# A change to a kernel

A Trainium2 kernel in raw Bass for eight cores. Each change is traced through the code before it is run; then its result is given, and at the end why.

## The inputs

From the reference program:

~~~python
kernel_name = 'mk_seq_preln_d1_jaxref_2048_bbcdf7'
def setup_inputs(seed: int = 0):
    np.random.seed(seed)
    _w = jnp.asarray
    def _L0_attn_setup():
        import jax, jax.numpy as jnp
        import numpy as np
        N_HEAD = 16
        N_KV_HEAD = 4
        HEAD_DIM = 128
        N_EMBD = 2048
        ROPE_BASE = 100000.0
        EPS = 1e-06
        MASK_VAL = -10000.0
        def _rope_tables(t, dtype):
            half = HEAD_DIM // 2
            inv_freq = 1.0 / ROPE_BASE ** (jnp.arange(half, dtype=jnp.float32) / half)
            freqs = jnp.arange(t, dtype=jnp.float32)[:, None] * inv_freq[None, :]
            return (jnp.cos(freqs).astype(dtype), jnp.sin(freqs).astype(dtype))
        def _apply_rope(x, cos, sin):
            x1, x2 = jnp.split(x, 2, axis=-1)
            c = cos[None, :, None, :]
            s = sin[None, :, None, :]
            return jnp.concatenate([x1 * c + x2 * s, -x1 * s + x2 * c], axis=-1)
        def _rms_norm(x):
            return x * jax.lax.rsqrt(jnp.mean(jnp.square(x), axis=-1, keepdims=True) + EPS)
        key = jax.random.key(seed)
        ks = jax.random.split(key, 5)
        b, t = (2, 2048)
        std = 0.02
        return {'x': jax.random.normal(ks[0], (b, t, N_EMBD), dtype=jnp.float32), 'wq': jax.random.normal(ks[1], (N_EMBD, N_HEAD * HEAD_DIM), dtype=jnp.float32) * std, 'wk': jax.random.normal(ks[2], (N_EMBD, N_KV_HEAD * HEAD_DIM), dtype=jnp.float32) * std, 'wv': jax.random.normal(ks[3], (N_EMBD, N_KV_HEAD * HEAD_DIM), dtype=jnp.float32) * std, 'wo': jax.random.normal(ks[4], (N_EMBD, N_EMBD), dtype=jnp.float32) * std}
    _L0_attn_in = _L0_attn_setup()
    def _L0_ffn_setup():
        import jax, jax.numpy as jnp
        import numpy as np
        DIM_IN = 2048
        DIM_HIDDEN = 8192
        key = jax.random.key(seed)
        k_x, k_g, k_u, k_d = jax.random.split(key, 4)
        s_in = 1.0 / np.sqrt(DIM_IN)
        s_hid = 1.0 / np.sqrt(DIM_HIDDEN)
        x = jax.random.normal(k_x, (4, 2048, DIM_IN), dtype=jnp.float32)
        w_gate = jax.random.uniform(k_g, (DIM_HIDDEN, DIM_IN), jnp.float32, -s_in, s_in)
        w_up = jax.random.uniform(k_u, (DIM_HIDDEN, DIM_IN), jnp.float32, -s_in, s_in)
        w_down = jax.random.uniform(k_d, (DIM_IN, DIM_HIDDEN), jnp.float32, -s_hid, s_hid)
        return {'x': x, 'w_gate': w_gate, 'w_up': w_up, 'w_down': w_down}
    _L0_ffn_in = _L0_ffn_setup()
    _d = {
        "L0_attn_x": _L0_attn_in["x"],
        "L0_attn_wq": _L0_attn_in["wq"],
        "L0_attn_wk": _L0_attn_in["wk"],
        "L0_attn_wv": _L0_attn_in["wv"],
        "L0_attn_wo": _L0_attn_in["wo"],
        "L0_ffn_w_gate": _L0_ffn_in["w_gate"],
        "L0_ffn_w_up": _L0_ffn_in["w_up"],
        "L0_ffn_w_down": _L0_ffn_in["w_down"],
    }
    _x0 = _d["L0_attn_x"]
    _d["L0_attn_x"] = jax.random.normal(jax.random.fold_in(jax.random.key(seed), 1), (4, 4096, 2048), dtype=_x0.dtype)
    del _x0
    return _d
~~~

## The kernel

This version passes the check below. Parts that the changes do not touch are left out, as marked.

~~~python
import numpy as np
import ml_dtypes
from contextlib import ExitStack
from collections import namedtuple
import concourse.bass as bass
import concourse.mybir as mybir
from concourse.bass_utils import run_bass_kernel_spmd
F32 = mybir.dt.float32
BF16 = mybir.dt.bfloat16
AF = mybir.ActivationFunctionType
ALU = mybir.AluOpType
BF = ml_dtypes.bfloat16
EPS_LN = 1e-5
EPS_RMS = 1e-6
ROPE_BASE = 100000.0
SCALE = float(np.float32(1.0) / np.sqrt(np.float32(128.0)))
B, T, D, NH, NKV, DH = 4, 4096, 2048, 16, 4, 8192
NS = 4
DK = D // 128
HC = DH // 128
NCORE = 2 * B
RING = 6
LEAD = 3
NPROB = 6
# ... lines 25 to 36 left out
def host_inputs(x, wq, wk, wv, wo, wg, wu, wd):
# ... lines 38 to 54 left out
        "eps": np.tile(np.array([[EPS_LN, EPS_RMS, 1.0] + [0.0] * 5], np.float32), (128, 1)),
# ... lines 56 to 62 left out
    for c in range(NCORE):
# ... lines 64 to 69 left out
        m["xo"] = np.ascontiguousarray(
            xT[:, own_tokens(ct)].reshape(DK, 128, NS, 512).transpose(2, 0, 1, 3))
        co, si = cosT[:, order], sinT[:, order]
        m["cs"] = np.ascontiguousarray(
# ... lines 74 to 86 stand in the diff
Unit = namedtuple("Unit", "u kind g a half bank prev num piece")
# ... lines 88 to 94 stand in the diff
        self.units = []
        self.pieces = []
# ... lines 97 to 100 left out
        self.k_of_pair = {}
        self.k_of_step = {}
        self.make_units()
# ... lines 104 to 119 stand in the diff
            num[s] += 1
            if piece is not None:
                self.piece_end[piece] = u
            return u
        def piece(name, i):
            self.pieces.append((name, i))
            self.piece_end.append(None)
            return len(self.pieces) - 1
# ... lines 128 to 159 stand in the diff
            self.q_unit[1, h] = unit("Q", 1, h, 0, w)
            self.q_pair[0, h] = self.q_pair[1, h] = pair("Q01", 0, h)
        self.window_end = [len(self.units)]
# ... lines 163 to 168 stand in the diff
            for h in range(NH):
                self.q_unit[j + 1, h] = unit("Q", j + 1, h, 0, piece("q", h))
# ... lines 171 to 206 left out
    def add(self, *it):
        self.items.append(it)
    def push(self, due, key, fn):
        self.pending.append((due, key, fn))
    def flush(self):
        again = True
        while again:
            again = False
            for i, (due, key, fn) in enumerate(self.pending):
                if due <= self.t:
                    del self.pending[i]
                    fn()
                    again = True
                    break
# ... lines 221 to 227 left out
    def dma(self, ready, us):
        self.td = max(self.td, ready) + us
        return self.td + 2.0
    def act(self, ready, us):
        self.ta = max(self.ta, ready) + us
        return self.ta
    def dve(self, ready, us):
        self.tv = max(self.tv, ready) + us
        return self.tv
# ... lines 237 to 239 left out
    def load_piece(self):
        w = self.loaded
        self.loaded += 1
        self.add("LW", w)
        self.pool(0, 1.0)
        self.at_piece[w] = self.dma(self.t, 4.8)
    def load_x(self, g):
        def one(dk):
            def fn():
                self.add("LX", g, dk)
                self.pool(0, 1.0)
                self.at_x[g] = self.dma(self.t, 2.4)
            return fn
        for dk in range(DK):
# ... lines 254 to 256 left out
        self.at_v[g] = self.dma(self.t, 19.0)
# ... lines 258 to 278 left out
    def force_pair(self, p):
        for q in range(self.pairs_done, p + 1):
            self.force(("sq", q))
            self.force(("rs", q))
            self.force(("rm", q))
    def unit_ready(self, u):
        un = self.units[u]
# ... lines 286 to 290 left out
        if un.kind == "X":
            r = max(r, self.at_x.get(un.g, 1e9))
            if any(k[:2] == ("lx", un.g) for _, k, _ in self.pending):
# ... lines 294 to 300 stand in the diff
        if un.kind == "O":
            r = max(r, self.at_y.get(un.g, 1e9))
        return r
    def before_unit(self, u):
        un = self.units[u]
# ... lines 306 to 308 left out
        if un.kind in "KQV":
# ... lines 310 to 317 left out
    def after_unit(self, u):
        un = self.units[u]
        t = self.t
        if un.kind == "X":
            if un.half == 0 and un.a == 0:
# ... lines 323 to 333 stand in the diff
                self.force_pair(p - 2)
            self.add("ROPE", u)
            self.free[u] = self.dve(t, 2.0)
            self.add("ADD", u)
            due = self.pool(self.tv, 1.2)
            if un.num % 2:
# ... lines 340 to 346 stand in the diff
                    for o in range(NOP):
                        self.add("OLD", o)
# ... lines 349 to 354 stand in the diff
            self.add("OST", u)
            if un.num + NOP < NS * DK:
                self.add("OLD", un.num + NOP)
        while self.loaded < len(self.pieces) and self.piece_end[self.loaded - RING] <= u:
            self.load_piece()
        if un.kind == "Q" and un.a == NH - 1 and un.g in (0, 2, 3):
            self.load_x({0: 2, 2: 3, 3: 4}[un.g])
        if un.kind == "O" and un.a == DK - 1 and un.g < 2:
            self.load_v(un.g + 2)
    def group_stats(self, g):
        t0 = self.ta
        if g == 4:
# ... lines 367 to 370 left out
            def one(dk):
                def fn():
                    self.add("LN", dk)
                    self.dve(0, 2.3)
                    if dk == DK - 1:
                        for i in range(2 * NRAW):
                            self.add("FP", i)
                return fn
# ... lines 379 to 385 stand in the diff
        self.at_r[g] = self.act(self.tv, 2.3)
# ... lines 387 to 396 left out
        for dk in range(DK):
            self.push(t0 + gap * dk, ("cn", g, dk), cn(dk))
    def fill(self, nmm, forced):
        done = 0
        while done < nmm and self.pos < self.limit:
            u = self.pos
            un = self.units[u]
            if self.mm == 0:
                if forced:
                    self.before_unit(u)
                r = self.unit_ready(u)
                if r > self.t:
                    if not forced:
                        return done
                    if r < 1e8:
                        self.t = r
                self.before_unit(u)
            lo = self.mm
            hi = DK if un.kind == "C" else min(DK, lo + min(nmm - done, 8))
            if un.kind == "X" and un.a == 1:
                for i in range(self.xsq, min(DK, hi + 2)):
                    self.add("XSQ", u, i)
                    self.act(0, 0.55)
                    self.xsq = i + 1
            self.add("MM", u, lo, hi)
            self.t += (hi - lo) * (0.03 if un.kind == "C" else MMT)
            done += hi - lo
            self.mm = hi
            if hi == DK:
                self.mm = 0
                self.xsq = 0
                self.pos += 1
                self.after_unit(u)
            self.flush()
        return done
# ... lines 432 to 487 left out
    def run(self):
# ... lines 489 to 492 left out
        self.pos = self.mm = self.xsq = 0
        self.loaded = 0
        self.at_piece, self.at_x, self.at_c, self.at_v, self.at_y, self.at_p = {}, {}, {}, {}, {}, {}
# ... lines 496 to 525 stand in the diff
        n0 = len(self.steps)
        ends = [sum(1 for s in self.steps if s.j <= j) for j in range(NS)]
# ... lines 528 to 551 left out
        for dk in range(DK):
# ... lines 553 to 570 left out
def A(t, off, dims):
    return bass.AP(t, off, [list(d) for d in dims])
class Chain:
    def __init__(self, sem):
        self.sem = sem
        self.n = 0
    def mark(self, instr):
        instr.then_inc(self.sem, 1)
        self.n += 1
def build_program():
    plan = Plan()
    units, steps, pairs, batches = plan.units, plan.steps, plan.pairs, plan.batches
    nc = bass.Bass("TRN2", target_bir_lowering=False)
    dram = {}
    for name, shape, dt in [
        ("xg", [NS, DK, 128, 1024], F32), ("xo", [NS, DK, 128, 512], F32),
        ("wq", [NH, 128, 2048], F32), ("wk", [NKV, 128, 2048], F32),
        ("wv", [128, DK * 512], F32), ("wo", [DK, 128, 2048], F32),
# ... lines 589 to 595 stand in the diff
    scr_o1 = nc.dram_tensor("scr_o1", [NS, DK, 128, 512], F32, kind="Internal").ap()
    scr_xn = nc.dram_tensor("scr_xn", [128, DK, 1024], BF16, kind="Internal").ap()
    es = ExitStack()
    def sem(name):
        return es.enter_context(nc.semaphore(name))
    place = [16512]
    def sb(name, ncol, dt=F32, at=None):
        off = place[0] if at is None else at
        t = nc.alloc_sbuf_tensor_at(name, [128, ncol], dt, offset=off)
        if at is None:
# ... lines 606 to 620 stand in the diff
        gated = sb("gated", HC * 1024, BF16, kv_at)
# ... lines 622 to 625 left out
        xb = sb("xb", DK * 1024, BF16, kv_at + 32768)
        qy_at = place[0]
        qy2 = sb("qy2", 2 * 8192, BF16)
        qy = [qy2[:, 0:8192], qy2[:, 8192:16384]]
        ring = [sb(f"ring{i}", 2048, BF16) for i in range(RING)]
        probs = [sb(f"probs{i}", 1024, BF16) for i in range(NPROB)]
        tail_at = place[0]
        t1 = [sb("t1a", 1024), sb("t1b", 1024)]
        t2 = [sb("t2a", 512), sb("t2b", 512)]
        sq = sb("sq", 2048, BF16)
        rinv = sb("rinv", 1024)
        cc = sb("cc", 1024)
        ss = sb("ss", 1024)
        hi = sb("hi", 512, BF16)
        lo = sb("lo", 512, BF16)
        yc = sb("yc", 512)
# ... lines 642 to 645 left out
        cco, sso = op[2], op[3]
        xgs = [xa, xb, xa, xa, xa]
# ... lines 648 to 663 left out
        ps = es.enter_context(nc.psum_tensor("ps", [128, 4096], F32))
        def bank(i, n=1):
            return ps[:, i * 512:(i + n) * 512]
        psY, psR = 4, 5
        d_con = sem("d_con")
# ... lines 669 to 674 stand in the diff
        d_os = [sem(f"d_os{i}") for i in range(NOP)]
# ... lines 676 to 678 left out
        t_un = sem("t_un")
        t_sc = sem("t_sc")
# ... lines 681 to 683 left out
        t_xc = sem("t_xc")
        a_ex = sem("a_ex")
        a_sq = sem("a_sq")
        a_xs = sem("a_xs")
        a_ri = sem("a_ri")
        a_xe = sem("a_xe")
        a_ce = sem("a_ce")
        a_vv = sem("a_vv")
# ... lines 692 to 699 left out
        v_rp = sem("v_rp")
        v_rm = sem("v_rm")
        v_oa = sem("v_oa")
        v_cn = sem("v_cn")
        v_ln = sem("v_ln")
        v_var = sem("v_var")
# ... lines 706 to 715 stand in the diff
        seen = 0
        for un in units:
# ... lines 718 to 748 left out
        def token_sums(e, q):
            blk2 = [[DK * 1024, 128], [8192, 2], [1024, 2], [1, 512]]
            at = 2 * q * 1024
            e.tensor_tensor(A(xt, 4096 + 2 * q * 512, [[12288, 128], [4096, 2], [512, 2], [1, 512]]),
                            A(xa, at, blk2), A(xa, at + 512, blk2), ALU.add)
            one = [[DK * 1024, 128], [1024, 2], [1, 512]]
            v_chain.mark(e.tensor_tensor(A(xt, 2 * q * 512, [[12288, 128], [512, 2], [1, 512]]),
                                         A(xa, at, one), A(xa, at + 8192 + 512, one), ALU.add))
            e.wait_ge(v_ch, v_chain.n)
            mid = A(xa, at + 512, [[DK * 1024, 128], [7680, 2], [1024, 2], [1, 512]])
            e.tensor_tensor(mid, mid, A(xa, at + 8704, [[DK * 1024, 128], [-8704, 2], [1024, 2], [1, 512]]),
                            ALU.subtract).then_inc(v_xt, 1)
        t_p = sem("t_p")
        def own(t, off, width):
            return A(t, off, [[width, 128], [128, 8], [1, 64]])
# ... lines 764 to 774 stand in the diff
                if un.kind == "K":
# ... lines 776 to 784 left out
            xnum = {u: i for i, u in enumerate(xx_units)}
            for it in plan.items:
                if it[0] == "MM":
                    un, first, end = units[it[1]], it[2], it[3]
                    if first == 0:
                        if un.prev is not None:
                            pv = units[un.prev]
                            e.wait_ge(copied[pv.kind], pv.num + 1)
                        if un.piece is not None:
# ... lines 794 to 804 stand in the diff
                            e.wait_ge(a_st, un.g + 1)
                            for m in range(8):
                                lhsT, rhs = part(un, m)
                                mm = e.matmul(ps[:, un.bank * 512 + m:un.bank * 512 + m + 1], lhsT, rhs,
                                              start=True, stop=True)
# ... lines 810 to 838 stand in the diff
                        b0 = (k % 2) * 1024 + c
                        kh = (st.h // 4) * 1024 + m * 128
                        mm = e.matmul(ps[:, b0:b0 + n], kT[g][:, kh:kh + 128],
                                      qy[st.j % 2][:, st.h * 512 + q0:st.h * 512 + q0 + n],
                                      start=True, stop=True)
# ... lines 844 to 851 stand in the diff
                    for i in range(2):
                        s = (p % 2) * 1024 + i * 512
                        mm = e.matmul(ps[:, (k % 2) * 1024 + i * 512:(k % 2) * 1024 + i * 512 + 512],
                                      ones, sq[:, s:s + 512], start=True, stop=True)
                    mm.then_inc(t_sc, 1)
                elif it[0] == "PV":
# ... lines 858 to 860 left out
                    else:
                        e.wait_ge(a_ex, plan.k_of_step[st.n] + 1)
                    if st.first:
# ... lines 864 to 869 stand in the diff
                        mm = e.matmul(ps[:, psY * 512 + q0:psY * 512 + q0 + n],
# ... lines 871 to 873 left out
                    mm.then_inc(t_pv, 1)
                elif it[0] == "SUM":
# ... lines 876 to 881 stand in the diff
                            lhs, pr[:, c:c + n], start=start, stop=stop)
                    if bt[0].masked:
# ... lines 884 to 889 left out
                        for i, (qd, pr, (_, c, q0, n, _m)) in enumerate(parts):
                            mm = quarter(qd, ones32, pr, c, q0, n,
# ... lines 892 to 905 left out
        def attention_scalar(e):
            ch = a_chain
            e.wait_ge(d_con, 32)
            nxs = 0
            for it in plan.items:
                if it[0] == "EXP":
# ... lines 912 to 915 left out
                    e.activation(probs[st.n % NPROB][:, 0:st.ncol],
                                 ps[:, (k % 2) * 1024:(k % 2) * 1024 + st.ncol],
                                 AF.Exp, scale=SCALE).then_inc(a_ex, 1)
                elif it[0] == "SQ":
                    p = it[1]
                    e.wait_ge(p_ad, 2 * p + 2)
# ... lines 922 to 928 stand in the diff
                    k, p = it[1], it[2]
                    e.wait_ge(t_sc, k + 1)
                    if p:
                        e.wait_ge(v_rm, p)
                    e.activation(rinv[:, :], ps[:, (k % 2) * 1024:(k % 2) * 1024 + 1024], AF.Ln,
                                 bias=eps_rms, scale=1.0 / 128.0).then_inc(a_ex, 1)
                    e.wait_ge(a_ex, k + 1)
                    e.activation(rinv[:, :], rinv[:, :], AF.Exp, scale=-0.5).then_inc(a_ri, 1)
                elif it[0] == "XSQ":
# ... lines 938 to 948 stand in the diff
                            for q in range(4):
                                e.wait_ge(d_x[un.g][q], 64 * x_turn[un.g])
                            e.wait_ge(t_un, xx_units[i - 1] + 1)
                            if all_pairs_before[un.u]:
                                e.wait_ge(t_sc, plan.k_of_pair[all_pairs_before[un.u] - 1] + 1)
                        if dk >= 4:
                            e.wait_ge(t_xc, 15 * i + dk - 3)
                        s = dk % 4
                    off = dk * 1024 + un.half * 512
# ... lines 958 to 972 stand in the diff
                    e.activation(rcol[:, un.g * 8:un.g * 8 + 8], bank(un.bank)[:, 0:8],
                                 AF.Copy).then_inc(a_ce, 1)
                elif it[0] == "RST":
# ... lines 976 to 978 left out
                    e.wait_ge(a_sl, ch.n)
                    e.activation(t1[1][:, :], t1[1][:, :], AF.Exp, scale=-0.5).then_inc(a_st, 1)
# ... lines 981 to 997 left out
        def attention_vector(e):
# ... lines 999 to 1001 left out
            for it in plan.items:
# ... lines 1003 to 1030 left out
                elif it[0] == "ROPE":
                    un = units[it[1]]
                    p, half = un.num // 2, un.num % 2
                    ta, tb = t1[p % 2], t2[half]
# ... lines 1035 to 1038 left out
                    elif un.g == 0:
                        c0, s0 = cco[:, :], sso[:, :]
                    else:
# ... lines 1042 to 1047 stand in the diff
                        e.wait_ge(p_ad, un.num - 1)
                    b0 = un.bank * 512
# ... lines 1050 to 1065 left out
                elif it[0] == "RM":
# ... lines 1067 to 1074 left out
                    elif pa.kind == "Q01":
                        e.wait_ge(t_un, plan.group_end["V", 1] + 1)
                        dst = A(qy2, pa.a * 512, [[2 * 8192, 128], [8192, 2], [1, 512]])
                        src = A(t1[pa.p % 2], 0, [[1024, 128], [512, 2], [1, 512]])
                        mul = A(rinv, 0, [[1024, 128], [512, 2], [1, 512]])
                    else:
                        e.wait_ge(t_un, plan.group_end["V", pa.g] + 1)
                        dst = qy[pa.g % 2][:, pa.a * 512:pa.a * 512 + 1024]
                        src, mul = t1[pa.p % 2][:, :], rinv[:, :]
                    tt(dst, src, mul, ALU.mult).then_inc(v_rm, 1)
                elif it[0] == "OADD":
                    un = units[it[1]]
                    i = un.num % NOP
                    e.wait_ge(t_un, un.u + 1)
                    e.wait_ge(d_ol[i], 16 * (un.num // NOP + 1))
# ... lines 1090 to 1099 stand in the diff
                    if g:
                        e.wait_ge(v_rm, all_pairs_before[xx_units[2 * g]])
                    ch.mark(tt(rinv[:, :], t1[0][:, :], t1[0][:, :], ALU.mult))
                    e.wait_ge(v_ch, ch.n)
                    tt(t1[1][:, :], t1[1][:, :], rinv[:, :], ALU.subtract).then_inc(v_var, 1)
                elif it[0] == "TAB":
                    g = it[1]
# ... lines 1107 to 1122 stand in the diff
                        e.wait_ge(a_st, 5)
# ... lines 1124 to 1127 left out
                    e.wait_ge(v_ch, ch.n)
                    tt(x, rinv[:, :], t1[1][:, :], ALU.mult).then_inc(v_ln, 1)
# ... lines 1130 to 1136 left out
        def attention_gpsimd(e):
            for it in plan.items:
                if it[0] == "LX":
# ... lines 1140 to 1142 left out
                    if g == 3 and dk == 0:
                        e.wait_ge(t_un, plan.q_unit[2, NH - 1] + 1)
                    if g == 4:
                        if dk == 0:
                            e.wait_ge(t_un, plan.q_unit[3, NH - 1] + 1)
                            for i in range(NOP):
                                e.wait_ge(d_os[i], 16 * (2 * DK // NOP))
                        src = A(scr_o1.tensor, dk * 128 * 512,
                                [[512, 128], [DK * 128 * 512, 2], [1, 512]])
# ... lines 1152 to 1159 stand in the diff
                    if w >= RING:
                        e.wait_ge(t_un, plan.piece_end[w - RING] + 1)
                    src = dram["wk"] if name == "k" else dram["wq"] if name == "q" else dram["wo"]
                    e.dma_start(out=ring[w % RING][:, :], in_=src[i, :, :]).then_inc(d_w[w % RING], 16)
                elif it[0] == "LV":
                    g = it[1]
                    if g:
                        e.wait_ge(t_un, plan.group_end["O", g - 2] + 1)
# ... lines 1168 to 1181 left out
        def attention_sync(e):
            e.dma_start(out=cb[:, :], in_=dram["cb"][:, :]).then_inc(d_con, 16)
            e.dma_start(out=eps[:, :], in_=dram["eps"][:, :]).then_inc(d_con, 16)
            for it in plan.items:
                if it[0] == "CS":
                    g = it[1]
# ... lines 1188 to 1193 stand in the diff
                    o = it[1]
                    i = o % NOP
                    if o < NOP:
                        e.wait_ge(v_rp, plan.rope_before[2])
                    else:
                        e.wait_ge(d_os[i], 16 * (o // NOP))
                    e.dma_start(out=op[i][:, :], in_=dram["xo"][o // DK, o % DK, :, :]).then_inc(d_ol[i], 16)
# ... lines 1201 to 1603 left out
~~~

## The check

Each version is built for the chip and then run in the instruction-level simulator with its race detector on. The run must end, and the outputs must be finite and agree with the reference within bounds. A version can fail by a data race, a semaphore race, a deadlock, NaN or inf, wrong values, a read of memory that it has not written, or a refusal by the build. The simulator fills memory that was never written with NaN and refuses most reads of bytes that still belong to an earlier tile.

## Change 1, to the kernel above

~~~diff
--- before.py
+++ after.py
@@ -74,13 +74,14 @@
             np.concatenate([co, co], 0).reshape(128, NS, 1024).transpose(1, 0, 2))
         m["sn"] = np.ascontiguousarray(
             np.concatenate([-si, si], 0).reshape(128, NS, 1024).transpose(1, 0, 2))
-        cb = np.zeros((128, 384), BF)
+        cb = np.zeros((128, 512), BF)
         cb[:, 0:128] = 1.0
         cb[0:128:32, 128:256] = 1.0
         p = np.arange(64)[:, None]
         q = np.arange(64)[None, :]
         cb[0:64, 256:320] = (p <= q)
         cb[64:128, 256:320] = (p < q) if ct == 0 else (p <= q)
+        cb[:, 384:512] = 1.0 / D
         m["cb"] = cb
         maps.append(m)
     return maps
@@ -88,7 +89,7 @@
 Step = namedtuple("Step", "n j h hd tiles ncol masked first final batch mnum")
 Pair = namedtuple("Pair", "p kind g a")
 MMT = 0.2157
-COPY_SEM = {"X": "xe", "C": "ce", "K": "rp", "Q": "rp", "V": "vv", "O": "oa"}
+COPY_SEM = {"A": "cw", "X": "xe", "C": "ce", "K": "rp", "Q": "rp", "V": "vv", "O": "oa"}
 class Plan:
     def __init__(self):
         self.items = []
@@ -104,16 +105,20 @@
         self.make_steps()
         self.run()
     def make_units(self):
-        num = {"xe": 0, "ce": 0, "rp": 0, "vv": 0, "oa": 0}
+        num = {"cw": 0, "xe": 0, "ce": 0, "rp": 0, "vv": 0, "oa": 0}
         at_bank = {}
         self.group_end = {}
+        self.turn = 0
         self.q_unit = {}
         self.q_pair = {}
         self.k_pair = {}
+        self.c_unit = {}
+        self.v_unit = {}
         def unit(kind, g, a, half, piece=None, bank=None):
             u = len(self.units)
             if bank is None:
-                bank = 6 + u % 2
+                bank = 6 + self.turn % 2
+                self.turn += 1
             s = COPY_SEM[kind]
             self.units.append(Unit(u, kind, g, a, half, bank, at_bank.get(bank), num[s], piece))
             at_bank[bank] = u
@@ -128,32 +133,49 @@
         def pair(kind, g, a):
             self.pairs.append(Pair(len(self.pairs), kind, g, a))
             return len(self.pairs) - 1
-        def stats(g):
-            for half in range(2):
-                unit("X", g, 0, half)
-                unit("X", g, 1, half)
-            if g < NS:
-                unit("C", g, 0, 0)
+        def stats(g, banks=(None,) * 4):
+            for i in range(4):
+                unit("X", g, i % 2, i // 2, None, banks[i])
+        def column(g, bank=None):
+            self.c_unit[g] = unit("C", g, 0, 0, None, bank)
+        def key(g, h, pc, banks=(None, None)):
+            unit("K", g, h, 0, pc, banks[0])
+            unit("K", g, h, 1, pc, banks[1])
+            self.k_pair[g] = pair("K", g, h)
         def keys(g, pcs):
             for h in range(NKV):
-                unit("K", g, h, 0, pcs[h])
-                unit("K", g, h, 1, pcs[h])
-                self.k_pair[g] = pair("K", g, h)
+                key(g, h, pcs[h])
+        def value(g, m, bank=None):
+            self.group_end["V", g] = self.v_unit[g, m] = unit("V", g, m, 0, None, bank)
         def values(g):
             for m in range(8):
-                self.group_end["V", g] = unit("V", g, m, 0)
+                value(g, m)
         def wo(j, lo=0, hi=DK):
             for dt in range(lo, hi):
                 self.group_end["O", j] = unit("O", j, dt, 0, piece("o", dt))
-        for i, b in enumerate((6, 7, 0, 1)):
-            unit("X", 0, i % 2, i // 2, None, b)
-        unit("C", 0, 0, 0)
         kp = [piece("k", h) for h in range(NKV)]
-        keys(0, kp)
-        values(0)
-        stats(1)
-        keys(1, kp)
-        values(1)
+        self.a_unit = [unit("A", 0, 0, 0, kp[0], 4), unit("A", 0, 1, 0, kp[1], 2)]
+        stats(0, (6, 7, 0, 1))
+        key(0, 0, kp[0], (4, 5))
+        key(0, 1, kp[1], (2, 3))
+        self.a_unit += [unit("A", 0, 2, 0, kp[2], 6), unit("A", 0, 3, 0, kp[3], 7)]
+        column(0, 0)
+        key(0, 2, kp[2], (6, 7))
+        self.a_unit.append(unit("A", 0, 4, 0, None, 1))
+        for m in range(4):
+            value(0, m, 4 + m % 2)
+        key(0, 3, kp[3], (6, 7))
+        for m in range(4, 8):
+            value(0, m, 4 + m % 2)
+        stats(1, (6, 7, 4, 5))
+        key(1, 0, kp[0], (6, 7))
+        column(1, 4)
+        key(1, 1, kp[1], (5, 4))
+        key(1, 2, kp[2], (6, 7))
+        key(1, 3, kp[3], (5, 4))
+        for m in range(8):
+            value(1, m, (6, 7, 5, 4)[m % 4])
+        self.last_in = dict(at_bank)
         for h in range(NH):
             w = piece("q", h)
             self.q_unit[0, h] = unit("Q", 0, h, 0, w)
@@ -163,6 +185,7 @@
         for j in (1, 2):
             wo(j - 1, 0, STAT_AT)
             stats(j + 1)
+            column(j + 1)
             wo(j - 1, STAT_AT, DK)
             keys(j + 1, [piece("k", h) for h in range(NKV)])
             values(j + 1)
@@ -294,7 +317,7 @@
                 r = 1e9
         if un.kind == "C":
             r = max(r, self.at_r.get(un.g, 1e9))
-        if un.kind in "KQV":
+        if un.kind in "KQV" and (un.g > 1 or un.kind == "Q"):
             r = max(r, self.at_c.get(un.g, 1e9))
         if un.kind == "V":
             r = max(r, self.at_v.get(un.g, 1e9))
@@ -323,11 +346,22 @@
                 self.force_pair(self.pairs_seen - 1)
             self.add("XE", u)
             self.free[u] = self.act(t, 0.7)
-            if un.a == 1 and un.half == 1:
+            if un.a == 1 and un.half == 1 and un.g > 1:
                 self.group_stats(un.g)
         elif un.kind == "C":
             self.add("CE", u)
             self.free[u] = self.act(t, 0.3)
+        elif un.kind == "A":
+            if un.a < NKV:
+                self.add("CW", u)
+                self.free[u] = self.dve(t, 2.3)
+            else:
+                self.add("AE", u)
+                self.free[u] = self.act(t, 0.7)
+                self.at_v[0] = self.at_v[1] = t + 3.0
+                for q in range(4):
+                    self.add("CV", q)
+                    self.dve(self.free[u], 2.3)
         elif un.kind in "KQ":
             p = un.num // 2
             if un.num % 2 == 0 and p >= 2:
@@ -340,7 +374,13 @@
                 self.pairs_seen = p + 1
                 self.pair_chain(p, due)
             if un.kind == "K" and un.g == 0 and un.a == NKV - 1 and un.half == 1:
+                self.k_last = u
+                self.add("TQ")
+                self.dve(0, 1.4)
                 self.add("CS", 1)
+                for m in range(4):
+                    self.add("CN", 0, m)
+                    self.dve(t, 1.2)
             if un.kind == "Q" and un.a == NH - 1 and un.g in (1, 2):
                 self.add("CS", un.g + 1)
                 if un.g == 1:
@@ -349,6 +389,9 @@
         elif un.kind == "V":
             self.add("VEV", u)
             self.free[u] = self.act(t, 0.7)
+            if un.g == 1 or un.g == 0 and un.a > 3:
+                self.add("CN", un.g, un.a)
+                self.at_c[un.g] = self.dve(t, 1.2)
         elif un.kind == "O":
             self.add("OADD", u)
             self.free[u] = self.dve(t, 0.8)
@@ -379,7 +422,7 @@
             for dk in range(DK):
                 self.push(tr + 4.0 * dk, ("ln", dk), one(dk))
             return
-        gap = 1.1 if g < 2 else 2.0
+        gap = 2.0
         self.add("VAR", g)
         self.dve(t0, 2.3)
         self.add("RST", g)
@@ -496,30 +539,84 @@
         self.at_r = {}
         self.free = {}
         self.pairs_done = self.pairs_seen = 0
-        self.add("CS", 0)
+        def one(u):
+            self.add("MM", u, 0, DK)
+            self.t = max(self.t, self.at_piece.get(self.units[u].piece, 0.0)) + 1.0
+        def group(us, k, dk, us_first):
+            for u in us:
+                self.add("MM", u, dk, dk + 1)
+            for u in us_first:
+                self.add("MM", u, dk, dk + 1)
+            self.t = max(self.t, k) + MMT * (len(us) + len(us_first))
+        for _ in range(2):
+            self.load_piece()
+        at = []
         for dk in range(DK):
             self.add("LX", 0, dk)
-            self.at_x[0] = self.dma(0, 2.4)
-        for _ in range(4):
+            at.append(self.dma(0, 1.75))
+        self.add("CS", 0)
+        for _ in range(2):
             self.load_piece()
         self.load_v(0)
-        self.at_v[1] = self.at_v[0]
+        self.at_v = {}
+        at_v = self.td + 2.0
         for dk in range(DK):
             self.add("LX", 1, dk)
-            self.at_x[1] = self.dma(0, 2.4)
+            self.at_x[1] = self.dma(0, 1.75)
         for _ in range(2):
             self.load_piece()
+        for u in self.a_unit[:2]:
+            one(u)
+            self.after_unit(u)
+        x0 = self.a_unit[1] + 1
         for dk in range(DK):
-            self.add("XSQ", 1, dk)
-            self.add("XSQ", 3, dk)
-            for u in range(4):
-                self.add("MM", u, dk, dk + 1)
-        self.t = self.at_x[0] + 1.0
-        self.pos = 4
-        for u in range(4):
+            self.add("XSQ", x0 + 1, dk)
+            self.add("XSQ", x0 + 3, dk)
+            group(range(x0, x0 + 4), at[dk], dk, range(x0 + 4, x0 + 8))
+        self.ta = max(self.ta, self.t)
+        for u in range(x0, x0 + 4):
             self.after_unit(u)
-        self.pos = 4
+        self.add("VAR", 0)
+        self.dve(self.ta, 2.3)
+        self.add("RST", 0)
+        self.act(self.tv, 2.3)
+        for u in self.a_unit[2:4]:
+            one(u)
+            self.after_unit(u)
+        self.add("TAB", 0)
+        self.dve(self.ta, 2.6)
+        self.add("MM", self.c_unit[0], 0, DK)
+        self.after_unit(self.c_unit[0])
+        h2 = self.c_unit[0] + 1
+        for u in (h2, h2 + 1):
+            self.add("MM", u, 0, DK)
+            self.t += DK * MMT
+        self.add("MM", h2 + 2, 0, DK)
+        self.t = max(self.t, at_v) + DK * MMT
+        for u in (x0 + 4, x0 + 5, h2 + 2, x0 + 6, x0 + 7, h2, h2 + 1):
+            self.after_unit(u)
         self.limit = self.window_end[0]
+        self.pos = h2 + 3
+        x1 = self.v_unit[0, 7] + 1
+        while self.pos < x1:
+            self.fill(8, True)
+        self.force_pair(self.pairs_seen - 1)
+        for dk in range(DK):
+            self.add("XSQ", x1 + 1, dk)
+            self.add("XSD", dk)
+            group(range(x1, x1 + 4), self.at_x[1], dk, ())
+            self.flush()
+        self.ta = max(self.ta, self.t)
+        self.tv = max(self.tv, self.t)
+        for u in range(x1, x1 + 4):
+            self.after_unit(u)
+        self.add("VAR", 1)
+        self.dve(self.ta, 2.3)
+        self.add("RST", 1)
+        self.at_r[1] = self.act(self.tv, 2.3)
+        self.add("TAB", 1)
+        self.dve(self.at_r[1], 2.6)
+        self.pos = x1 + 4
         while self.pos <= self.q_unit[1, LEAD]:
             self.fill(8, True)
         window = -1
@@ -589,7 +686,7 @@
         ("wg", [HC, 128, 2048], F32), ("wu", [HC, 128, 2048], F32),
         ("wd", [DK * 4, 128, 2048], F32),
         ("cs", [NS, 128, 1024], F32), ("sn", [NS, 128, 1024], F32),
-        ("cb", [128, 384], BF16), ("eps", [128, 8], F32),
+        ("cb", [128, 512], BF16), ("eps", [128, 8], F32),
     ]:
         dram[name] = nc.dram_tensor(name, shape, dt, kind="ExternalInput").ap()
     out = nc.dram_tensor("outT", [2, DK, 128, 1024], F32, kind="ExternalOutput").ap()
@@ -606,15 +703,16 @@
             place[0] += ncol * (4 if dt == F32 else 2)
         return t
     with es:
-        cb = sb("cb_s", 384, BF16)
+        cb = sb("cb_s", 512, BF16)
         eps = sb("eps_s", 8)
         rcol = sb("rcol", 32)
-        place[0] = 16512 + 1024
+        place[0] = 16512 + 1280
         ones = cb[:, 0:128]
         selm = cb[:, 128:256]
         mask = cb[:, 256:320]
         zero32 = cb[:, 320:352]
         ones32 = cb[:, 0:32]
+        avg = cb[:, 384:512]
         eps_ln, eps_rms = eps[:, 0:1], eps[:, 1:2]
         xa = sb("xa", DK * 1024, BF16)
         kv_at = place[0]
@@ -669,6 +767,12 @@
         d_w = [sem(f"d_w{i}") for i in range(RING)]
         d_xa = [sem(f"d_xa{i}") for i in range(4)]
         d_xb = [sem(f"d_xb{i}") for i in range(4)]
+        d_x0 = [sem(f"d_x0{i}") for i in range(DK)]
+        v_cw = sem("v_cw")
+        v_cv = sem("v_cv")
+        a_av = sem("a_av")
+        v_xs = sem("v_xs")
+        v_tq = sem("v_tq")
         d_cs = sem("d_cs")
         d_v = sem("d_v")
         d_ol = [sem(f"d_ol{i}") for i in range(NOP)]
@@ -706,10 +810,12 @@
         v_tb = sem("v_tb")
         v_ch = sem("v_ch")
         p_ad = sem("p_ad")
-        copied = {"X": a_xe, "C": a_ce, "K": v_rp, "Q": v_rp, "V": a_vv, "O": v_oa}
+        copied = {"A": v_cw, "X": a_xe, "C": a_ce, "K": v_rp, "Q": v_rp, "V": a_vv, "O": v_oa}
         a_chain, v_chain = Chain(a_sl), Chain(v_ch)
         k_pair, q_pair = plan.k_pair, plan.q_pair
-        x_turn = {0: 1, 1: 1, 2: 2, 3: 3, 4: 4}
+        def centred(g):
+            return 8 * (g + 1) if g < 2 else 16 + DK * (g - 1)
+        x_turn = {1: 1, 2: 1, 3: 2, 4: 3}
         d_x = [d_xa, d_xb, d_xa, d_xa, d_xa]
         xx_units = [un.u for un in units if un.kind == "X" and un.a == 1]
         all_pairs_before = {}
@@ -764,11 +870,15 @@
         def attention_tensor(e):
             def part(un, dk):
                 x = xgs[un.g] if un.kind in "XKQV" else None
+                if un.kind == "A":
+                    if un.a < NKV:
+                        return avg, ring[un.piece % RING][:, dk * 128:dk * 128 + 128]
+                    return avg, qy[1][:, dk * 512:dk * 512 + 512]
                 wt = None if un.piece is None else ring[un.piece % RING]
                 if un.kind == "X":
                     if un.a == 0:
                         return ones, x[:, dk * 1024 + un.half * 512:dk * 1024 + un.half * 512 + 512]
-                    s = dk % 4 if un.g else 2 * (dk % 2) + un.half
+                    s = dk % 4 if un.g > 1 else 2 * (dk % 2) + un.half
                     return ones, sq[:, s * 512:s * 512 + 512]
                 if un.kind == "C":
                     return t1[1][0:1, dk * 128:dk * 128 + 128], eps[0:1, 2:3]
@@ -794,11 +904,15 @@
                             e.wait_ge(d_w[un.piece % RING], 16 * (un.piece // RING + 1))
                         if un.u == 0:
                             e.wait_ge(d_con, 32)
+                        if un.kind == "A" and un.a == NKV:
+                            e.wait_ge(d_v, 16)
+                        if un.kind == "K" and un.g < 2:
+                            e.wait_ge(v_cw, un.a + 1)
                         if un.kind == "X" and un.g:
                             for i in range(4):
                                 e.wait_ge(d_x[un.g][i], 64 * x_turn[un.g])
-                        if un.kind in "KQV" and un.g > 0:
-                            e.wait_ge(v_cn, DK * (un.g + 1))
+                        if un.kind == "Q" or un.kind in "KV" and un.g > 1:
+                            e.wait_ge(v_cn, centred(un.g))
                         if un.kind == "V":
                             e.wait_ge(d_v, 16 * max(1, un.g))
                         if un.kind == "C":
@@ -810,29 +924,33 @@
                             mm.then_inc(t_un, 1)
                             continue
                     for dk in range(first, end):
-                        if un.kind == "X" and un.g == 0 and dk % 4 == 0 and un.a == 0:
-                            e.wait_ge(d_x[0][dk // 4], 64)
+                        if un.kind == "X" and un.g == 0 and un.a == 0:
+                            e.wait_ge(d_x0[dk], 16)
                         if un.kind == "X" and un.a == 1:
                             if un.g == 0:
                                 e.wait_ge(a_xs, 2 * dk + un.half + 1)
+                            elif un.g == 1 and un.half == 1:
+                                e.wait_ge(v_xs, dk + 1)
+                            elif un.g == 1:
+                                e.wait_ge(a_xs, 2 * DK + dk + 1)
                             else:
-                                e.wait_ge(a_xs, DK * xnum[un.u] + dk + 1)
-                        if un.kind == "K" and un.g == 0 and un.a == 0 and un.half == 0:
-                            e.wait_ge(v_cn, dk + 1)
+                                e.wait_ge(a_xs, DK * (xnum[un.u] - 1) + dk + 1)
+                        if un.kind == "V" and un.g == 0 and un.a == 0 and dk % 4 == 0:
+                            e.wait_ge(v_cv, dk // 4 + 1)
                         if un.kind == "O":
                             e.wait_ge(v_ym, NH * un.g + dk + 1)
                         lhsT, rhs = part(un, dk)
-                        mm = e.matmul(bank(un.bank), lhsT, rhs, start=dk == 0, stop=dk == DK - 1)
+                        dst = bank(un.bank)
+                        if un.kind == "A" and un.a < NKV:
+                            dst = dst[:, 0:128]
+                        mm = e.matmul(dst, lhsT, rhs, start=dk == 0, stop=dk == DK - 1)
                         if dk == DK - 1:
                             mm.then_inc(t_un, 1)
                         elif un.kind == "X" and un.a == 1:
                             mm.then_inc(t_xc, 1)
                 elif it[0] == "S":
                     st, k = steps[it[1]], it[2]
-                    if k < 2:
-                        e.wait_ge(a_xe, 4)
-                    else:
-                        e.wait_ge(a_ex, k - 1)
+                    e.wait_ge(a_ex, k - 1)
                     if st.first:
                         e.wait_ge(v_rm, max(q_pair[st.j, st.h], k_pair[st.j]) + 1)
                     for (g, m), c, q0, n, _ in st.tiles:
@@ -844,8 +962,12 @@
                     mm.then_inc(t_sc, 1)
                 elif it[0] == "RS":
                     k, p = it[1], it[2]
-                    if k < 2:
+                    if k == 0:
                         e.wait_ge(a_xe, 4)
+                        e.wait_ge(a_ce, 1)
+                        e.wait_ge(a_av, 1)
+                    elif k == 1:
+                        e.wait_ge(v_rp, 4)
                     else:
                         e.wait_ge(a_ex, k - 1)
                     e.wait_ge(a_sq, p + 1)
@@ -864,6 +986,9 @@
                         e.wait_ge(a_vv, 8 * (st.j + 1))
                         if st.hd:
                             e.wait_ge(v_yc, st.hd)
+                        else:
+                            last = units[plan.last_in[psY]]
+                            e.wait_ge(copied[last.kind], last.num + 1)
                     pr = probs[st.n % NPROB]
                     nt = len(st.tiles)
                     for i, ((g, m), c, q0, n, _) in enumerate(st.tiles):
@@ -876,6 +1001,9 @@
                     bt = [steps[n] for n in batches[it[1]]]
                     if bt[0].first and bt[0].hd:
                         e.wait_ge(a_rl, bt[0].hd)
+                    elif bt[0].first:
+                        last = units[plan.last_in[psR]]
+                        e.wait_ge(copied[last.kind], last.num + 1)
                     def quarter(qd, lhs, pr, c, q0, n, start, stop):
                         return e.matmul(
                             ps[32 * qd:32 * qd + 32, psR * 512 + q0:psR * 512 + q0 + n],
@@ -922,7 +1050,7 @@
                     if p >= 2:
                         e.wait_ge(t_sc, plan.k_of_pair[p - 2] + 1)
                     if nxs:
-                        e.wait_ge(t_un, xx_units[nxs - 1] + 1)
+                        e.wait_ge(t_un, nxs)
                     e.activation(sq[:, (p % 2) * 1024:(p % 2) * 1024 + 1024], t1[p % 2][:, :],
                                  AF.Square).then_inc(a_sq, 1)
                 elif it[0] == "RLN":
@@ -938,11 +1066,19 @@
                     un, dk = units[it[1]], it[2]
                     x = xgs[un.g]
                     if un.g == 0:
-                        if un.half == 0 and dk % 4 == 0:
-                            e.wait_ge(d_x[0][dk // 4], 64)
+                        if un.half == 0:
+                            e.wait_ge(d_x0[dk], 16)
                         if dk >= 2:
                             e.wait_ge(t_xc, 2 * (dk - 2) + un.half + 1)
                         s = 2 * (dk % 2) + un.half
+                    elif un.g == 1:
+                        if dk == 0:
+                            for q in range(4):
+                                e.wait_ge(d_xb[q], 64)
+                            e.wait_ge(t_sc, plan.k_of_pair[all_pairs_before[un.u] - 1] + 1)
+                        if dk >= 2:
+                            e.wait_ge(t_xc, 2 * (DK - 1) + 2 * (dk - 2) + 1)
+                        s = 2 * (dk % 2)
                     else:
                         i = xx_units.index(un.u)
                         if dk == 0:
@@ -958,15 +1094,23 @@
                     e.activation(sq[:, s * 512:s * 512 + 512], x[:, off:off + 512],
                                  AF.Square).then_inc(a_xs, 1)
                     if dk == DK - 1:
-                        nxs += 1
+                        nxs = (xx_units[3] if un.g == 1 else un.u) + 1
                 elif it[0] == "XE":
                     un = units[it[1]]
                     e.wait_ge(t_un, un.u + 1)
                     if un.a == 0 and un.half == 0:
                         if all_pairs_before[un.u]:
                             e.wait_ge(v_rm, all_pairs_before[un.u])
+                    if un.a == 0 and un.g < 2:
+                        e.activation(A(op[un.g], un.half * 256, [[512, 128], [64, 4], [1, 64]]),
+                                     A(ps, un.bank * 512, [[4096, 128], [128, 4], [1, 64]]),
+                                     AF.Copy, scale=1.0 / D)
                     e.activation(t1[un.a][:, un.half * 512:un.half * 512 + 512], bank(un.bank),
                                  AF.Copy, scale=1.0 / D).then_inc(a_xe, 1)
+                elif it[0] == "AE":
+                    un = units[it[1]]
+                    e.wait_ge(t_un, un.u + 1)
+                    e.activation(yc[:, :], bank(un.bank), AF.Copy).then_inc(a_av, 1)
                 elif it[0] == "CE":
                     un = units[it[1]]
                     e.wait_ge(t_un, un.u + 1)
@@ -1042,6 +1186,10 @@
                         c0, s0 = own(cc, 0, 1024), own(ss, 0, 1024)
                     e.wait_ge(t_un, un.u + 1)
                     e.wait_ge(v_tb, un.g + 1)
+                    if un.kind == "Q" and un.g == 0:
+                        e.wait_ge(v_tq, 1)
+                    if un.kind == "K" and un.a == 1 and un.half == 0:
+                        e.wait_ge(t_un, plan.c_unit[un.g] + 1)
                     if half == 0 and p >= 2:
                         e.wait_ge(v_rm, p - 1)
                     if un.num >= 2:
@@ -1090,10 +1238,39 @@
                     tt(op[i][:, :], bank(un.bank), op[i][:, :], ALU.add).then_inc(v_oa, 1)
                 elif it[0] == "CN":
                     g, dk = it[1], it[2]
+                    if g < 2:
+                        e.wait_ge(t_un, max(plan.v_unit[g, dk], plan.k_last if g == 0 else 0) + 1)
+                        x = A(xgs[g], dk * 128, [[DK * 1024, 128], [1024, DK], [1, 64]])
+                        tt(x, x, A(op[g], dk * 64, [[512, 128], [0, DK], [1, 64]]),
+                           ALU.subtract).then_inc(v_cn, 1)
+                    else:
+                        if dk == 0:
+                            e.wait_ge(a_xe, 4 * (g + 1))
+                        x = xgs[g][:, dk * 1024:dk * 1024 + 1024]
+                        tt(x, x, t1[0][:, :], ALU.subtract).then_inc(v_cn, 1)
+                elif it[0] == "CW":
+                    un = units[it[1]]
+                    e.wait_ge(t_un, un.u + 1)
+                    w = ring[un.piece % RING]
+                    cols = A(w, 0, [[2048, 128], [128, DK], [1, 128]])
+                    tt(cols, cols, A(ps, un.bank * 512, [[4096, 128], [0, DK], [1, 128]]),
+                       ALU.subtract).then_inc(v_cw, 1)
+                elif it[0] == "CV":
+                    q = it[1]
+                    e.wait_ge(a_av, 1)
+                    w = A(qy2, 8192 + q * 2048, [[2 * 8192, 128], [512, 4], [1, 512]])
+                    tt(w, w, A(yc, 0, [[512, 128], [0, 4], [1, 512]]), ALU.subtract).then_inc(v_cv, 1)
+                elif it[0] == "XSD":
+                    dk = it[1]
                     if dk == 0:
-                        e.wait_ge(a_xe, 4 * (g + 1))
-                    x = xgs[g][:, dk * 1024:dk * 1024 + 1024]
-                    tt(x, x, t1[0][:, :], ALU.subtract).then_inc(v_cn, 1)
+                        for q in range(4):
+                            e.wait_ge(d_xb[q], 64)
+                        e.wait_ge(t_sc, plan.k_of_pair[all_pairs_before[xx_units[3]] - 1] + 1)
+                    if dk >= 2:
+                        e.wait_ge(t_xc, 2 * (DK - 1) + 2 * (dk - 2) + 2)
+                    x = xb[:, dk * 1024 + 512:dk * 1024 + 1024]
+                    q = 2 * (dk % 2) + 1
+                    tt(sq[:, q * 512:q * 512 + 512], x, x, ALU.mult).then_inc(v_xs, 1)
                 elif it[0] == "VAR":
                     g = it[1]
                     e.wait_ge(a_xe, 4 * (g + 1))
@@ -1107,16 +1284,13 @@
                     e.wait_ge(a_st, g + 1)
                     e.wait_ge(d_cs, 32 * (g + 1))
                     r = t1[1][:, :]
-                    if g == 0:
-                        ch.mark(tt(cc[:, :], cc[:, :], r, ALU.mult))
-                        ch.mark(tt(ss[:, :], ss[:, :], r, ALU.mult))
-                        e.wait_ge(v_ch, ch.n)
-                        d8 = [[512, 128], [64, 8], [1, 64]]
-                        e.tensor_copy(A(cco, 0, d8), own(cc, 0, 1024))
-                        e.tensor_copy(A(sso, 0, d8), own(ss, 0, 1024)).then_inc(v_tb, 1)
-                    else:
-                        tt(cc[:, :], cc[:, :], r, ALU.mult)
-                        tt(ss[:, :], ss[:, :], r, ALU.mult).then_inc(v_tb, 1)
+                    tt(cc[:, :], cc[:, :], r, ALU.mult)
+                    tt(ss[:, :], ss[:, :], r, ALU.mult).then_inc(v_tb, 1)
+                elif it[0] == "TQ":
+                    e.wait_ge(v_tb, 1)
+                    d8 = [[512, 128], [64, 8], [1, 64]]
+                    e.tensor_copy(A(cco, 0, d8), own(cc, 0, 1024))
+                    e.tensor_copy(A(sso, 0, d8), own(ss, 0, 1024)).then_inc(v_tq, 1)
                 elif it[0] == "LN":
                     dk = it[1]
                     if dk == 0:
@@ -1152,8 +1326,9 @@
                         dst = A(xa, dk * 1024, [[DK * 1024, 128], [512, 2], [1, 512]])
                         e.dma_start(out=dst, in_=src).then_inc(d_x[g][dk // 4], 16)
                     else:
+                        done = d_x[g][dk // 4] if g else d_x0[dk]
                         e.dma_start(out=xgs[g][:, dk * 1024:dk * 1024 + 1024],
-                                    in_=dram["xg"][g, dk, :, :]).then_inc(d_x[g][dk // 4], 16)
+                                    in_=dram["xg"][g, dk, :, :]).then_inc(done, 16)
                 elif it[0] == "LW":
                     w = it[1]
                     name, i = plan.pieces[w]
@@ -1188,6 +1363,9 @@
                     if g:
                         e.wait_ge(v_rp, plan.rope_before[g])
                         e.wait_ge(v_tb, g)
+                        e.wait_ge(v_tq, 1)
+                    else:
+                        e.wait_ge(d_x0[7], 16)
                     e.dma_start(out=cc[:, :], in_=dram["cs"][g, :, :]).then_inc(d_cs, 16)
                     e.dma_start(out=ss[:, :], in_=dram["sn"][g, :, :]).then_inc(d_cs, 16)
                 elif it[0] == "OLD":
~~~

### Trace

1. Hunks in order.
- `cb` grows to 512 columns; 384:512 holds 1/D.
- `COPY_SEM` and `copied` gain kind "A" (`v_cw`).
- `make_units` gives A, X, C, K and V units of groups 0 and 1 explicit banks and a new order; `turn` drives the default banks 6/7; `last_in` is recorded.
- Planner: X, A, K and V hooks; `run` gets a hand-written prologue.
- SBUF: `avg`, and `place` at 16512+1280.
- Semaphores: `d_x0`, `v_cw`, `v_cv`, `a_av`, `v_xs`, `v_tq`; `x_turn` drops by one for g≥2.
- Tensor: new waits for A, K, Q, V, X, S, RS, PV, SUM.
- Scalar: XSQ, XE, AE, SQ. Vector: ROPE wait, CN, CW, CV, XSD, TAB, TQ. DMA: LX, CS.

2. Arithmetic. Does centring weights replace centring x? x minus its mean, times W, equals x times (W minus its column mean). `avg.T @ w[dk]` summed over 16 dk gives each column's mean on all partitions; 1/2048 is exact in bf16. CW subtracts 128 columns broadcast over DK; CV subtracts 512 columns, four dk at a time, 4×2048 = 8192 columns. Q still needs centred x. CN uses columns dk*128 to +63 of every 1024 block, the own 64 of each 128, against `op[g][dk*64]`. XE writes `half*256` as four 64s, so token block m lands at m*64. These agree.

3. Unit numbers. u0 A0 b4, u1 A1 b2, u2–5 X b6,7,0,1, u6/7 K0 b4,5, u8/9 K1 b2,3, u10/11 A2,A3 b6,7, u12 C b0, u13/14 K2 b6,7, u15 A4 b1, u16–19 V b4,5,4,5, u20/21 K3 b6,7, u22–25 V, u26–29 X b6,7,4,5. `t_un` is a count compared with u+1, so must last matmuls be issued in unit order? They are: the dk=15 group emits u2..u5 and then u6..u9; then u10, u11, u12, u13, u14, u15, and `pos = h2+3` = 16. The X1 group ends 26,27,28,29. The calls to `after_unit` in another order do not alter this count.

4. Bank handover. A4 has num 4 under "cw", but only four CWs exist, so a successor in bank 1 would wait for `v_cw` 5 for ever. Is there one? No later explicit list names bank 1, and the default is 6 or 7. Bank 1 next goes to RS k=0, which waits `a_av` 1, `a_xe` 4 and `a_ce` 1. RS k=1 writes banks 2,3, last read by ROPE u8/u9, and waits `v_rp` 4. S drops its k<2 branch; eight K pairs come first, so k is at least 8.
Other successors: u6 waits `v_cw` 1, u8 `v_cw` 2, u10 `a_xe` 1, u13 `v_cw` 3, u15 `a_xe` 4, u16 `v_rp` 1. In the interleaved loop every `first == 0` wait runs at dk 0. The eight open groups are in eight banks, so no `first_mm` clears another's bits; the Trainium skill's PSUM page makes the clear cover one bank. Banks 4 and 5 pass to PV and SUM behind V(1,7) and V(1,6), `a_vv` 16 and 15, issued before the first step because the fill runs up to `q_unit[1, LEAD]`.

5. Square slots. Group 0: `t_xc` gains two per dk for 15 dk, total 30. Group 1: u27 makes 30+2dk+1 and u29 30+2dk+2. At dk=2 XSQ waits 31 and XSD 32, exactly the dk=0 reads; at dk=15 they wait 57 and 58, the dk=13 reads. Group 2 has i=4, base 60, matching. `a_xs`: 32 in group 0, 16 in group 1, so group 2 starts at 48 = DK*(4-1). The tensor wait for u27 is 32+dk+1; u29 uses `v_xs` dk+1. The earlier SQ owner of `sq` is closed by `t_sc` for the last pair, in XSQ and in XSD. Later SQ waits `t_un` 30.

6. t1 reuse. K now runs before centring; does ROPE spoil the statistics? Pair 0 writes `t1[0]`, which VAR has read; VAR marks that read and waits for it on `v_ch`. Pair 1 writes `t1[1]`, which C reads on Tensor: ROPE with `un.a == 1 and un.half == 0` waits `c_unit + 1`. In group 1, p=5 is odd and C (u32) precedes K(1,1). TAB reads `t1[1]` earlier in the same queue, and ROPE waits `v_tb`, which TAB's last instruction raises. Group 1's XE waits `v_rm` for all earlier pairs. CN of groups 0 and 1 no longer needs `t1[0]`, since it reads `op[g]`; VAR waited for `a_xe` 4(g+1) on that queue. The unmarked first activation in XE precedes the marked one on the strict FIFO Scalar queue, so `a_xe` follows it.

7. CN against raw readers. Group 0 subtracts in xa while K3 and V may still read: it waits `max(v_unit[0,m], k_last) + 1`, with `k_last` u21. For m=0 that is `t_un` 22; for m=7, 26. Group 1: all K precede V, so `v_unit` suffices. Q waits 8(g+1), that is 8 and 16; group 2 waits 32 = 16 + 16 more. XSQ and XSD reads of x ended before VAR passed.

8. Weights in place. K waits `v_cw` a+1 and V(0,0) waits `v_cv` dk//4+1. CW waits for the A matmul, itself behind `d_w`; CV waits `a_av`, and AE waits `t_un` 16, so A4 has read raw V weights. Group 1 reuses the same ring slots, held because `piece_end` is K(1,h). `qy[1]` is kept until V(1) ends, by the Q01 RM wait. CW has one PSUM input, legal for Vector.

9. Deadlock. Vector order: CW0, CW1, VAR, CW2, CW3, TAB, ROPE u6, u7, CV0–3, ROPE u8, u9, RM 0, ROPE u13. CV needs AE, AE needs A4, and A4 needs `d_v` 16 and `a_xe` 4; none needs a later Vector item. RS k=0 is appended after A4's MM, so `a_av` can arrive. RM 0 precedes ROPE u13's `v_rm` 1 through `force_pair(0)`. The fill of 8 ends each unit on a multiple, so `pos` stops at u26 exactly.

10. Tables and loads. TQ waits `v_tb` 1 and copies cc/ss into op[2], op[3]; Q of group 0 waits `v_tq`; CS 1 waits `v_tq` before overwriting. CS 0 waits `d_x0[7]` 16, one DMA. `d_xa` now starts at group 2, matching `x_turn` 1. OLD into op[0], op[1] waits `v_rp` of Q ropes that follow CN through `v_cn`. Uses of `d_xa` totals in the omitted feed-forward lines cannot be seen.

11. Space. cb 1024 + eps 32 + rcol 128 = 1184, under 1280. Growth is 256 bytes; the full total cannot be formed. The visible later tiles are whole KiB; from 17792 to 229376 there are 211584 bytes, 206 whole KiB, the same number as before the change.

12. Weighing. No fault was found on the printed lines. The riskiest access is CN rewriting xa in place beneath raw K and V matmuls, closed by `e.wait_ge(t_un, max(plan.v_unit[g, dk], plan.k_last if g == 0 else 0) + 1)`. The remaining doubt lies in omitted planner lines and later users of `d_xa`. The forecast is a pass.

Verdict before the run: it passes the check (chance of passing: 80 in 100).

### Result

The version passed the check.

## Why change 1 passed

A near version failed with a data race:

~~~text
RaceCondition: Single-core race (core 0)
READ(xa_46) without proper synchronization with prior op WRITE(xa_46) which is DVE instruction #32, but this READ is only synchronized with DVE instructions through #28.
Prior Instruction I-28684 : DVE TensorTensor out=[dt.bfloat16@xa_46_set:[[16384, 128], [1024, 16], [1, 64]]] in=[dt.bfloat16@xa_46_set:[[16384, 128], [1024, 16], [1, 64]], dt.float32@op0_82_set:[[512, 128], [0, 16], [1, 64]]] op=AluOpType.subtract  update:S[v_cn]++1
[cut]
~~~

From that version to this one:

~~~diff
--- before.py
+++ after.py
@@ -375,7 +375,11 @@
                 self.pair_chain(p, due)
             if un.kind == "K" and un.g == 0 and un.a == NKV - 1 and un.half == 1:
+                self.k_last = u
                 self.add("TQ")
                 self.dve(0, 1.4)
                 self.add("CS", 1)
+                for m in range(4):
+                    self.add("CN", 0, m)
+                    self.dve(t, 1.2)
             if un.kind == "Q" and un.a == NH - 1 and un.g in (1, 2):
                 self.add("CS", un.g + 1)
@@ -386,5 +390,5 @@
             self.add("VEV", u)
             self.free[u] = self.act(t, 0.7)
-            if un.g < 2:
+            if un.g == 1 or un.g == 0 and un.a > 3:
                 self.add("CN", un.g, un.a)
                 self.at_c[un.g] = self.dve(t, 1.2)
@@ -1236,5 +1240,5 @@
                     g, dk = it[1], it[2]
                     if g < 2:
-                        e.wait_ge(t_un, plan.v_unit[g, dk] + 1)
+                        e.wait_ge(t_un, max(plan.v_unit[g, dk], plan.k_last if g == 0 else 0) + 1)
                         x = A(xgs[g], dk * 128, [[DK * 1024, 128], [1024, DK], [1, 64]])
                         tt(x, x, A(op[g], dk * 64, [[512, 128], [0, DK], [1, 64]]),
~~~

The easiest place to break was the in-place centring of `xa`. K and V of group 0 now multiply raw x by centred weights, and their wait on `v_cn` is gone: only `un.kind == "Q" or un.kind in "KV" and un.g > 1` still waits. CN must therefore stay behind every raw reader of the columns that it rewrites.

The unit order makes this more than V's business. `key(0, 3, ...)` is u20 and u21, placed after V(0,0) to V(0,3), which are u16 to u19. The near version queued CN(0,m) right after V(0,m) and waited only `plan.v_unit[g, dk] + 1`, that is `t_un` 17 to 20 for m = 0 to 3. Nothing then ordered those writes against u20 and u21. Its message names a CN write (`xa_46`, `op0_82`, `v_cn`) and an unordered READ of `xa_46`; the reader is likely a K(0,3) matmul, as the pair is cut off.

Here `max(plan.v_unit[g, dk], plan.k_last if g == 0 else 0) + 1` gives 22 for m = 0 to 3, and those four CNs are emitted after u21's ROPE. For m = 4 to 7 V's own 23 to 26 is larger. The message reports the READ as coming after the WRITE with no order between them; the deciding rule, that an in-place overwrite and a read of the same bytes by another engine must be ordered, comes from the message and the code.

On a chip. No chip run of this version is shown, and a pass in the simulator leaves that open.

The trace in hindsight. The forecast was right. Step 7 decided it: it recounted `t_un` 22 for m=0 and 26 for m=7, with `k_last` u21, and step 12 named that rewrite as the riskiest access and that same wait as what closes it. The near version's failure shows that the race is real; here those four CNs also stand behind u21's ROPE, which itself waits for `t_un` 22. Step 7 assumes that V(0,m) reads only block m of x, and the V branch of `part` is left out. Step 10's `rope_before` and the later uses of `d_xa` also rest on left-out lines, and the pass settles them for the simulator only; step 11's total rests on left-out lines too, and the build settles it.

To carry over. When a change lets readers use a buffer before it is rewritten in place, list every such reader in issue order, engine by engine, and check that each rewrite is ordered after the last one on each engine that touches its columns, and after every DMA that reads them, not just after the reader it is paired with.
